# Full-size result buffer with one store semaphore, and fewer cross-engine waits in the GroupNorm-2 and output stages

A Trainium2 kernel in raw Bass, reviewed for correctness before it was run.

## The reference

~~~python
import numpy as np
import jax
import jax.numpy as jnp
def _softmax(x, axis=-1):
    return jax.nn.softmax(x, axis=axis)
def _gelu(x):
    return jax.nn.gelu(x, approximate=True)
def _silu(x):
    return jax.nn.silu(x)
def _sigmoid(x):
    return jax.nn.sigmoid(x)
def _layernorm(x, axis=-1, eps=1e-05):
    m = jnp.mean(x, axis=axis, keepdims=True)
    v = jnp.var(x, axis=axis, keepdims=True)
    return (x - m) / jnp.sqrt(v + eps)
def _scatter_add(tgt, idx, src, axis=0):
    return tgt.at[idx].add(src)
def _segment_sum(src, seg, n):
    return jax.ops.segment_sum(src, seg, n)
kernel_name = 'mk_conv_preact_d1_conv_nchw256_r4_664ca6'
def setup_inputs(seed: int=0):
    np.random.seed(seed)
    _w = jnp.asarray
    def _rec_inputs():
        import jax
        import jax.numpy as jnp
        _gk = jax.random.key(seed)
        x = -0.0003929 + 0.9999 * jax.random.normal(jax.random.fold_in(_gk, 1), (16, 64, 16, 16), jnp.float32)
        return x
    x = _rec_inputs()
    def _L0_conv_setup():
        import jax, jax.numpy as jnp
        import numpy as np
        HEADS = 8
        DIM_HEAD = 16
        DIM = 64
        HIDDEN = HEADS * DIM_HEAD
        EPS = 1e-05
        def group_norm(x, w, b, groups, eps=EPS):
            B, C, H, W = x.shape
            xg = x.reshape(B, groups, C // groups, H, W)
            mu = xg.mean(axis=(2, 3, 4), keepdims=True)
            var = xg.var(axis=(2, 3, 4), keepdims=True)
            xg = (xg - mu) * jax.lax.rsqrt(var + eps)
            x = xg.reshape(B, C, H, W)
            return x * w[None, :, None, None] + b[None, :, None, None]
        key = jax.random.key(seed)
        ks = jax.random.split(key, 4)
        B, H, W = (16, 16, 16)
        x = jax.random.normal(ks[0], (B, DIM, H, W), dtype=jnp.float32)
        qkv_w = jax.random.normal(ks[1], (3 * HIDDEN, DIM), dtype=jnp.float32) * 0.02
        qkv_b = jnp.zeros((3 * HIDDEN,), dtype=jnp.float32)
        out_w = jax.random.normal(ks[2], (DIM, HIDDEN), dtype=jnp.float32) * 0.02
        out_b = jnp.zeros((DIM,), dtype=jnp.float32)
        gn1_w = jnp.ones((DIM,), dtype=jnp.float32)
        gn1_b = jnp.zeros((DIM,), dtype=jnp.float32)
        gn2_w = jnp.ones((DIM,), dtype=jnp.float32)
        gn2_b = jnp.zeros((DIM,), dtype=jnp.float32)
        return {'x': x, 'gn1_w': gn1_w, 'gn1_b': gn1_b, 'qkv_w': qkv_w, 'qkv_b': qkv_b, 'out_w': out_w, 'out_b': out_b, 'gn2_w': gn2_w, 'gn2_b': gn2_b}
    _L0_conv_all = _L0_conv_setup()
    _L0_conv_in = {k: v for k, v in _L0_conv_all.items() if k in ('gn1_w', 'gn1_b', 'qkv_w', 'qkv_b', 'out_w', 'out_b', 'gn2_w', 'gn2_b')}
    del _L0_conv_all
    return {'x': x, 'L0_conv_gn1_w': _L0_conv_in['gn1_w'], 'L0_conv_gn1_b': _L0_conv_in['gn1_b'], 'L0_conv_qkv_w': _L0_conv_in['qkv_w'], 'L0_conv_qkv_b': _L0_conv_in['qkv_b'], 'L0_conv_out_w': _L0_conv_in['out_w'], 'L0_conv_out_b': _L0_conv_in['out_b'], 'L0_conv_gn2_w': _L0_conv_in['gn2_w'], 'L0_conv_gn2_b': _L0_conv_in['gn2_b']}
def reference(x, L0_conv_gn1_w, L0_conv_gn1_b, L0_conv_qkv_w, L0_conv_qkv_b, L0_conv_out_w, L0_conv_out_b, L0_conv_gn2_w, L0_conv_gn2_b):
    import jax
    import jax.numpy as jnp
    def _L0_conv_ref(x, gn1_w, gn1_b, qkv_w, qkv_b, out_w, out_b, gn2_w, gn2_b):
        import jax, jax.numpy as jnp
        import numpy as np
        HEADS = 8
        DIM_HEAD = 16
        DIM = 64
        HIDDEN = HEADS * DIM_HEAD
        EPS = 1e-05
        def group_norm(x, w, b, groups, eps=EPS):
            B, C, H, W = x.shape
            xg = x.reshape(B, groups, C // groups, H, W)
            mu = xg.mean(axis=(2, 3, 4), keepdims=True)
            var = xg.var(axis=(2, 3, 4), keepdims=True)
            xg = (xg - mu) * jax.lax.rsqrt(var + eps)
            x = xg.reshape(B, C, H, W)
            return x * w[None, :, None, None] + b[None, :, None, None]
        B, C, H, W = x.shape
        n = H * W
        scale = DIM_HEAD ** (-0.5)
        res = x
        xn = group_norm(x, gn1_w, gn1_b, 32)
        qkv = jnp.einsum('oc,bchw->bohw', qkv_w, xn) + qkv_b[None, :, None, None]
        q, k, v = jnp.split(qkv, 3, axis=1)
        q = q.reshape(B, HEADS, DIM_HEAD, n) * scale
        k = k.reshape(B, HEADS, DIM_HEAD, n)
        v = v.reshape(B, HEADS, DIM_HEAD, n)
        q_norm = jax.nn.softmax(q, axis=-1)
        k_norm = jax.nn.softmax(k, axis=-2)
        context = jnp.einsum('bhdn,bhen->bhde', k_norm, v)
        out = jnp.einsum('bhde,bhdn->bhen', context, q_norm)
        out = out.reshape(B, HIDDEN, H, W)
        out = jnp.einsum('oc,bchw->bohw', out_w, out) + out_b[None, :, None, None]
        out = group_norm(out, gn2_w, gn2_b, 1)
        return out + res
    def _gn(v, G=32, eps=1e-05):
        B_, C_, H_, W_ = v.shape
        g = v.reshape(B_, G, C_ // G, H_, W_)
        m = jnp.mean(g, axis=(2, 3, 4), keepdims=True)
        s = jnp.var(g, axis=(2, 3, 4), keepdims=True)
        return ((g - m) / jnp.sqrt(s + eps)).reshape(v.shape)
    def _ln_c(v, eps=1e-06):
        m = jnp.mean(v, axis=1, keepdims=True)
        s = jnp.var(v, axis=1, keepdims=True)
        return (v - m) / jnp.sqrt(s + eps)
    def _ln_t(v, eps=1e-05):
        m = jnp.mean(v, axis=-1, keepdims=True)
        s = jnp.var(v, axis=-1, keepdims=True)
        return (v - m) / jnp.sqrt(s + eps)
    def _to_tokens(v):
        B_, C_, H_, W_ = v.shape
        return v.reshape(B_, C_, H_ * W_).transpose(0, 2, 1)
    def _from_tokens(t, like):
        B_, C_, H_, W_ = like.shape
        return t.transpose(0, 2, 1).reshape(B_, C_, H_, W_)
    x = x + _L0_conv_ref(_gn(x), L0_conv_gn1_w, L0_conv_gn1_b, L0_conv_qkv_w, L0_conv_qkv_b, L0_conv_out_w, L0_conv_out_b, L0_conv_gn2_w, L0_conv_gn2_b)
    return x
_drawn_inputs = setup_inputs
def setup_inputs(seed=0):
    import zlib
    import numpy as np
    out = dict(_drawn_inputs(seed))
    spreads = {'L0_conv_gn1_w': (1.0, 0.6),
     'L0_conv_gn1_b': (0.0, 0.507),
     'L0_conv_qkv_b': (0.0, 0.1),
     'L0_conv_out_b': (0.0, 0.1),
     'L0_conv_gn2_w': (1.0, 0.2),
     'L0_conv_gn2_b': (0.0, 0.1)}
    factors = {'L0_conv_qkv_w': 3.233}
    for name, (base, spread) in spreads.items():
        noise = np.random.default_rng([zlib.crc32(name.encode()), seed]).standard_normal(out[name].shape)
        drawn = base * np.exp(spread * noise) if base else spread * noise
        out[name] = jnp.asarray(drawn.astype(out[name].dtype))
    for name, factor in factors.items():
        out[name] = (out[name] * factor).astype(out[name].dtype)
    return out
~~~

## The kernel before

This version passed the check below.

~~~python
import numpy as np
import concourse.bass as bass
import concourse.mybir as mybir
from contextlib import ExitStack
F32 = mybir.dt.float32
F32R = mybir.dt.float32r
ALU = mybir.AluOpType
ACT = mybir.ActivationFunctionType
AX = mybir.AxisListType
IMAGES, CHANNELS, SIDE = 16, 64, 16
PIX = SIDE * SIDE
HEADS, DIM = 8, 16
HIDDEN = HEADS * DIM
PAIRS = IMAGES // 2
P = 2 * CHANNELS
CHUNKS = PIX // 128
BLOCKS = 2 * CHUNKS
GROUPS = 32
GROUP_CH = CHANNELS // GROUPS
EPS = 1e-5
QSCALE = DIM ** -0.5
GROUPED = ((0, 1), (1, 3), (3, 5), (5, 8))
DIRECT = 2
DMA = 16
GN1_W, GN1_B, OUT_B, GN2_W, GN2_B, PARAMS = range(6)
CENTER, AVG_IMAGE, HEAD_MASK, MATRICES = range(4)
def attention_kernel(nc, x, params, weights, b_qkv, matrices, out):
    ctx = ExitStack()
    with ctx:
        def sb(name, shape, dt=F32):
            return ctx.enter_context(nc.sbuf_tensor(name, shape, dt))
        def sem(name):
            return ctx.enter_context(nc.semaphore(name))
        x_sb = sb("x_sb", [P, PAIRS, PIX])
        par_avg = sb("par_avg", [P, PARAMS + P])
        par, avg_group = par_avg[:, 0:PARAMS], par_avg[:, PARAMS:PARAMS + P]
        mats = sb("mats", [P, MATRICES, P])
        w_all = sb("w_all", [P, 3 * HIDDEN + CHANNELS])
        w_f, wo_sb = w_all[:, 0:3 * HIDDEN], w_all[:, 3 * HIDDEN:]
        w_hi = sb("w_hi", [P, 3 * HIDDEN], F32R)
        w_lo = sb("w_lo", [P, 3 * HIDDEN], F32R)
        brow = sb("brow", [P, 3 * HIDDEN])
        bsplit = sb("bsplit", [P, 3 * HIDDEN], F32R)
        ones = sb("ones", [P, 512], F32R)
        xstat = sb("xstat", [P, PAIRS, 6])
        xmv = sb("xmv", [P, PAIRS, 2])
        dev = sb("dev", [P, PAIRS])
        dev2 = sb("dev2", [P, PAIRS])
        gvar = sb("gvar", [P, PAIRS])
        pow_in = sb("pow_in", [P, PAIRS, 2])
        rstd = sb("rstd", [P, PAIRS, 2])
        minus_half = sb("minus_half", [P, 2 * PAIRS])
        coef_a = sb("coef_a", [P, PAIRS])
        mean_a = sb("mean_a", [P, PAIRS])
        coef_b = sb("coef_b", [P, PAIRS])
        coef_p = sb("coef_p", [P, PAIRS])
        mean_r = sb("mean_r", [P, PAIRS])
        rest0 = sb("rest0", [P, PAIRS])
        xn = sb("xn", [P, 2, PIX])
        split = sb("split", [P, 2, 2, PIX], F32R)
        xt = sb("xt", [P, 2, 2, PIX], F32R)
        kmx = sb("kmx", [128, BLOCKS * HEADS])
        ek = sb("ek", [128, 2, BLOCKS * HIDDEN])
        tree = sb("tree", [128, BLOCKS * HEADS, 8])
        tree2 = sb("tree2", [128, BLOCKS * HEADS, 4])
        tree3 = sb("tree3", [128, BLOCKS * HEADS, 2])
        ks = sb("ks", [128, 2, BLOCKS * HEADS])
        rks = sb("rks", [128, BLOCKS * HEADS])
        vs = sb("vs", [128, 2, BLOCKS * HIDDEN])
        nqmax = sb("nqmax", [HIDDEN, 2, 2])
        eq = sb("eq", [HIDDEN, 2, 2, PIX])
        qs = sb("qs", [HIDDEN, 2, 2])
        rq = sb("rq", [HIDDEN, 2, 2])
        ctxm = sb("ctxm", [HIDDEN, 2, HIDDEN])
        fold = sb("fold", [HIDDEN, 2, 2, CHANNELS])
        ostat = sb("ostat", [P, 6])
        omv = sb("omv", [P, 2, 2])
        cdev = sb("cdev", [P, 2])
        msq = sb("msq", [P, 2])
        ve = sb("ve", [P, 2])
        orstd = sb("orstd", [P, 2])
        obc = sb("obc", [P, 1])
        tm = sb("tm", [P, 2])
        tt = sb("tt", [P, 2, PIX])
        skip = sb("skip", [P, 2, PIX])
        res = sb("res", [P, 2, PIX])
        def bank(name, shape):
            return ctx.enter_context(nc.psum_tensor(name, shape, F32))
        kv_ps = [bank(f"kv_ps{u}", [128, BLOCKS, 2, HEADS, DIM]) for u in range(2)]
        q_ps = bank("q_ps", [128, 2, PIX])
        c_ps = bank("c_ps", [128, 512])
        o_ps = [bank(f"o_ps{u}", [128, 512]) for u in range(2)]
        MEAN, VAR = PIX, PIX + 1
        ctx_ps = c_ps[:, 0:2 * HIDDEN]
        fold_ps = c_ps[:, 2 * HIDDEN:2 * HIDDEN + 2 * CHANNELS]
        gavg_banks = (o_ps[0], o_ps[1]) * 2
        x_in = [sem(f"x_in{n}") for n in range(len(GROUPED))]
        par_in, mats_in, w_in, b_in = (sem(n) for n in ("par_in", "mats_in", "w_in", "b_in"))
        b_zero = sem("b_zero")
        ones_ready = sem("ones_ready")
        w_step = sem("w_step")
        w_ready = sem("w_ready")
        b_step = sem("b_step")
        b_ready = sem("b_ready")
        obc_done, obc_ready = sem("obc_done"), sem("obc_ready")
        xstat_ready, xmv_ready, gavg_done = sem("xstat_ready"), sem("xmv_ready"), sem("gavg_done")
        gn_step, pow_ready, rstd_ready = sem("gn_step"), sem("pow_ready"), sem("rstd_ready")
        coef_ready = sem("coef_ready")
        xn_ready, hi_ready, lo_ready = sem("xn_ready"), sem("hi_ready"), sem("lo_ready")
        xt_in = [sem(f"xt_in{u}") for u in range(2)]
        image1_done, kv_done, q_done = sem("image1_done"), sem("kv_done"), sem("q_done")
        kmax_ready, ksub_ready, kexp_ready = sem("kmax_ready"), sem("ksub_ready"), sem("kexp_ready")
        tree_step = sem("tree_step")
        ksum_ready, rks_ready, vs_ready = sem("ksum_ready"), sem("rks_ready"), sem("vs_ready")
        qmax_ready, qexp_ready, rq_ready = sem("qmax_ready"), sem("qexp_ready"), sem("rq_ready")
        ctx_done, ctxm_ready, fold_done, fold_ready = (
            sem("ctx_done"), sem("ctxm_ready"), sem("fold_done"), sem("fold_ready"))
        out_done, ostat_ready, omv_ready = sem("out_done"), sem("ostat_ready"), sem("omv_ready")
        cen_done, cdev_ready, msq_ready = sem("cen_done"), sem("cdev_ready"), sem("msq_ready")
        var_done, ve_ready, gn2_ready = sem("var_done"), sem("ve_ready"), sem("gn2_ready")
        tm_ready = sem("tm_ready")
        tt_ready, res_ready = sem("tt_ready"), sem("res_ready")
        stored = [sem(f"stored{u}") for u in range(2)]
        def at(j, u, lag):
            return 2 * j + u + lag, (u + lag) % 2, j + (u + lag) // 2
        def rows(image):
            return slice(image * CHANNELS, (image + 1) * CHANNELS)
        def there(p):
            return not isinstance(p, int) or 0 <= p < PAIRS
        def stacked(p):
            return not isinstance(p, int) or DIRECT <= p < PAIRS
        def wait(eng, semaphore, value):
            if not isinstance(value, int) or value > 0:
                eng.wait_ge(semaphore, value)
        def run_pipeline(eng, step, first, steady, last):
            a, b = steady if LOOPS else (last + 1, last + 1)
            for i in range(first, a):
                step(i // 2, i % 2)
            if b > a:
                with eng.Fori(a // 2, b // 2) as j:
                    for i in (a, a + 1):
                        step(j + (i // 2 - a // 2), i % 2)
            for i in range(b, last + 1):
                step(i // 2, i % 2)
        def group_of(p):
            return next(g for g, (a, b) in enumerate(GROUPED) if p < b) if isinstance(p, int) else len(GROUPED) - 1
        def of(tensor, p):
            return tensor[:, bass.ds(p, 1)]
        block = ctx.enter_context(nc.Block())
        @block.sync
        def _(sp):
            x_pair = x.rearrange("(p b) c n -> p (b c) n", b=2)
            o_pair = out.rearrange("(p b) c n -> p (b c) n", b=2)
            for n, (a, b) in enumerate(GROUPED):
                sp.dma_start(x_sb[:, a:b, :], x_pair[a:b].rearrange("p c n -> c p n")).then_inc(x_in[n], DMA)
            def stack(j, u):
                p, r, h = at(j, u, 2)
                if not stacked(p):
                    return
                wait(sp, hi_ready, p - 1)
                wait(sp, q_done, p - 1)
                for part in range(2):
                    if part:
                        wait(sp, lo_ready, p - 1)
                    for image in range(2):
                        sp.dma_start(xt[rows(part), r, image, :].bitcast(F32),
                                     split[rows(image), r, part, :].bitcast(F32)).then_inc(xt_in[r], DMA)
            def store(j, u):
                p, r, h = at(j, u, -3)
                if not there(p):
                    return
                wait(sp, res_ready, p + 1)
                sp.dma_start(o_pair[p], res[:, r, :]).then_inc(stored[r], DMA)
            def step(j, u):
                stack(j, u)
                store(j, u)
            run_pipeline(sp, step, 0, (4, 6), PAIRS + 2)
            for u in range(2):
                sp.wait_ge(stored[u], DMA * PAIRS // 2)
        @block.gpsimd
        def _(pool):
            nc.gpsimd.memset(brow[:], 0.0).then_inc(b_zero, 1)
            nc.gpsimd.memset(minus_half[:], -0.5)
            nc.gpsimd.memset(ones[:].bitcast(F32), 1.0).then_inc(ones_ready, 1)
            def group_rstd(g):
                a, b = GROUPED[g]
                pool.wait_ge(pow_ready, g + 1)
                nc.gpsimd.tensor_tensor(
                    rstd[:, a:b, :], pow_in[:, a:b, :],
                    minus_half[:, 2 * a:2 * b].rearrange("p (a t) -> p a t", t=2),
                    ALU.pow).then_inc(rstd_ready, 1)
            def low_part(j, u):
                p, r, h = at(j, u, 2)
                if not stacked(p):
                    return
                wait(pool, hi_ready, p - 1)
                nc.gpsimd.tensor_tensor(split[:, r, 1, :], xn[:, r, :], split[:, r, 0, :].bitcast(F32),
                                        ALU.subtract).then_inc(lo_ready, 1)
            def key_sums(j, u):
                p, r, h = at(j, u, 0)
                if not there(p) or (isinstance(p, int) and p == PAIRS - 1):
                    return
                wait(pool, kexp_ready, p + 1)
                wait(pool, tree_step, 3 * p)
                e = ek[:, r, :].rearrange("p (g d) -> p g d", d=DIM)
                nc.gpsimd.tensor_tensor(tree[:], e[:, :, 0:8], e[:, :, 8:16], ALU.add).then_inc(tree_step, 1)
                pool.wait_ge(tree_step, 3 * p + 1)
                nc.gpsimd.tensor_tensor(tree2[:], tree[:, :, 0:4], tree[:, :, 4:8],
                                        ALU.add).then_inc(tree_step, 1)
                pool.wait_ge(tree_step, 3 * p + 2)
                wait(pool, ksum_ready, p)
                nc.gpsimd.tensor_tensor(tree3[:], tree2[:, :, 0:2], tree2[:, :, 2:4],
                                        ALU.add).then_inc(tree_step, 1)
                pool.wait_ge(tree_step, 3 * p + 3)
                wait(pool, rks_ready, p - 1)
                nc.gpsimd.tensor_tensor(ks[:, r, :], tree3[:, :, 0], tree3[:, :, 1],
                                        ALU.add).then_inc(ksum_ready, 1)
            def gn2_scale(j, u):
                p, r, h = at(j, u, -3)
                if not there(p):
                    return
                wait(pool, ve_ready, p + 1)
                wait(pool, res_ready, p - 1)
                nc.gpsimd.tensor_tensor(orstd[:, r:r + 1], ve[:, r:r + 1], minus_half[:, 0:1],
                                        ALU.pow).then_inc(gn2_ready, 1)
            def step(j, u):
                low_part(j, u)
                gn2_scale(j, u)
                key_sums(j, u)
            pool.wait_ge(par_in, DMA)
            pool.wait_ge(ones_ready, 1)
            group_rstd(0)
            group_rstd(1)
            pool.wait_ge(w_step, 2)
            nc.gpsimd.tensor_tensor(w_lo[:], w_f, w_hi[:].bitcast(F32), ALU.subtract).then_inc(w_ready, 1)
            group_rstd(2)
            step(0, 0)
            group_rstd(3)
            run_pipeline(pool, step, 1, (4, 6), PAIRS + 2)
        @block.scalar
        def _(act):
            act.dma_start(par_avg[:], params).then_inc(par_in, DMA)
            act.dma_start(w_all[:], weights).then_inc(w_in, DMA)
            act.wait_ge(b_zero, 1)
            act.dma_start(brow[0:33:32, :], b_qkv).then_inc(b_in, DMA)
            act.dma_start(mats[:], matrices).then_inc(mats_in, DMA)
            act.preload_act_table(ACT.Exp)
            def split_weights():
                act.wait_ge(w_step, 1)
                nc.scalar.activation(w_hi[:], w_f[:], ACT.Copy).then_inc(w_step, 1)
            def affine(j, u):
                p, r, h = at(j, u, 3)
                if not there(p):
                    return
                wait(act, coef_ready, group_of(p) + 1)
                if stacked(p - 2):
                    wait(act, lo_ready, p - 3)
                else:
                    wait(act, q_done, p - 1)
                nc.scalar.activation(xn[:, r, :], x_sb[:, p, :], ACT.Identity, bias=of(coef_b, p),
                                     scale=of(coef_a, p)).then_inc(xn_ready, 1)
            def high_part(j, u):
                p, r, h = at(j, u, 3)
                if not stacked(p):
                    return
                wait(act, xn_ready, p + 1)
                wait(act, xt_in[r], 4 * DMA * (h - 1))
                nc.scalar.activation(split[:, r, 0, :], xn[:, r, :], ACT.Copy).then_inc(hi_ready, 1)
            def key_exp(j, u):
                p, r, h = at(j, u, 0)
                if not there(p):
                    return
                wait(act, ksub_ready, p + 1)
                nc.scalar.activation(ek[:, r, :], ek[:, r, :], ACT.Exp).then_inc(kexp_ready, 1)
            def query_exp(j, u):
                p, r, h = at(j, u, 0)
                if not there(p):
                    return
                wait(act, qmax_ready, p + 1)
                wait(act, out_done, p - 1)
                wait(act, rq_ready, p - 1)
                for image in range(2):
                    last = nc.scalar.activation(eq[:, r, image, :], q_ps[:, image, :], ACT.Exp,
                                                bias=nqmax[:, r, image:image + 1],
                                                accum_out=qs[:, r, image:image + 1])
                last.then_inc(qexp_ready, 1)
            def fold_copy(j, u):
                p, r, h = at(j, u, -1)
                if not there(p):
                    return
                wait(act, fold_done, p + 1)
                wait(act, rq_ready, p + 1)
                wait(act, out_done, p - 1)
                for image in range(2):
                    last = nc.scalar.activation(fold[:, r, image, :],
                                                fold_ps[:, image * CHANNELS:(image + 1) * CHANNELS],
                                                ACT.Copy, scale=rq[:, r, image:image + 1])
                last.then_inc(fold_ready, 1)
            def residual(j, u):
                p, r, h = at(j, u, -3)
                if not there(p):
                    return
                wait(act, coef_ready, group_of(p) + 1)
                wait(act, res_ready, p - 1)
                nc.scalar.activation(skip[:, r, :], x_sb[:, p, :], ACT.Identity, bias=of(rest0, p),
                                     scale=of(coef_p, p))
            def shift_output(j, u):
                p, r, h = at(j, u, -3)
                if not there(p):
                    return
                wait(act, ve_ready, p + 1)
                wait(act, tm_ready, p + 1)
                wait(act, res_ready, p - 1)
                nc.scalar.activation(tt[:, r, :], o_ps[r][:, 0:PIX], ACT.Identity,
                                     bias=tm[:, r:r + 1],
                                     scale=par[:, GN2_W:GN2_W + 1]).then_inc(tt_ready, 1)
            def step(j, u):
                residual(j, u)
                shift_output(j, u)
                key_exp(j, u)
                affine(j, u)
                query_exp(j, u)
                fold_copy(j, u)
                high_part(j, u)
            affine(-2, 1)
            split_weights()
            affine(-1, 0)
            affine(-1, 1)
            high_part(-1, 1)
            key_exp(0, 0)
            query_exp(0, 0)
            affine(0, 0)
            high_part(0, 0)
            run_pipeline(act, step, 1, (4, 6), PAIRS - 1)
            residual(4, 0)
            residual(4, 1)
            fold_copy(4, 0)
            shift_output(4, 0)
            shift_output(4, 1)
            residual(5, 0)
            shift_output(5, 0)
        @block.tensor
        def _(pe):
            def warm_up(count, bank=c_ps):
                to = bank[:] if bank is c_ps else bank[:, 0:2, :, :, :]
                for n in range(count):
                    nc.tensor.matmul(to, ones[:, 0:128], ones[:], start=True, stop=True, skip_group_check=True)
            def group_average(g):
                a, b = GROUPED[g]
                pe.wait_ge(xmv_ready, g + 1)
                wait(pe, coef_ready, g - 1)
                nc.tensor.matmul(gavg_banks[g][:, 0:2 * (b - a)], avg_group,
                                 xmv[:, a:b, :], start=True, stop=True).then_inc(gavg_done, 1)
            def keys_values(j, u):
                p, r, h = at(j, u, 1)
                if not stacked(p):
                    return
                wait(pe, xt_in[r], 4 * DMA * (h)   )
                wait(pe, vs_ready, p - 1)
                for image in range(2):
                    for chunk in range(CHUNKS):
                        nc.tensor.matmul(kv_ps[r][:, image * CHUNKS + chunk, :, :, :], ones[:, 0:128],
                                         bsplit[:, HIDDEN:3 * HIDDEN], start=(chunk == 0), stop=False,
                                         skip_group_check=True)
                    for chunk in range(CHUNKS):
                        pixels = xt[:, r, image, chunk * 128:(chunk + 1) * 128]
                        for w in (w_hi, w_lo):
                            ins = nc.tensor.matmul(kv_ps[r][:, image * CHUNKS + chunk, :, :, :], pixels,
                                                   w[:, HIDDEN:3 * HIDDEN], start=False,
                                                   stop=(chunk == CHUNKS - 1 and w is w_lo),
                                                   skip_group_check=True)
                ins.then_inc(kv_done, 1)
            def queries(j, u):
                p, r, h = at(j, u, 1)
                if not stacked(p):
                    return
                wait(pe, xt_in[r], 4 * DMA * (h)   )
                wait(pe, qexp_ready, p)
                nc.tensor.matmul(q_ps[:, :, :], bsplit[:, 0:HIDDEN],
                                 ones[:].rearrange("p (i n) -> p i n", i=2), start=True, stop=False,
                                 skip_group_check=True)
                for w in (w_hi, w_lo):
                    ins = nc.tensor.matmul(q_ps[:, :, :], w[:, 0:HIDDEN], xt[:, r, :, :], start=False,
                                           stop=(w is w_lo), skip_group_check=True)
                ins.then_inc(q_done, 1)
            def context(j, u):
                p, r, h = at(j, u, -1)
                if not there(p):
                    return
                wait(pe, vs_ready, p + 1)
                wait(pe, fold_ready, p)
                for blk in range(BLOCKS):
                    image, chunk = divmod(blk, CHUNKS)
                    cols = slice(blk * HIDDEN, (blk + 1) * HIDDEN)
                    ins = nc.tensor.matmul(ctx_ps[:, image * HIDDEN:(image + 1) * HIDDEN],
                                           vs[:, r, cols], ek[:, r, cols],
                                           start=(blk == 0), stop=(chunk == CHUNKS - 1), skip_group_check=True)
                ins.then_inc(ctx_done, 1)
            def folds(j, u):
                p, r, h = at(j, u, -1)
                if not there(p):
                    return
                wait(pe, ctxm_ready, p + 1)
                for image in range(2):
                    ins = nc.tensor.matmul(fold_ps[:, image * CHANNELS:(image + 1) * CHANNELS],
                                           ctxm[:, image, :], wo_sb[:], start=False, stop=True,
                                           skip_group_check=True)
                ins.then_inc(fold_done, 1)
            def outputs(j, u):
                p, r, h = at(j, u, -2)
                if not there(p):
                    return
                wait(pe, fold_ready, p + 1)
                wait(pe, tt_ready, p - 1)
                for image in range(2):
                    ins = nc.tensor.matmul(o_ps[r][image * CHANNELS:(image + 1) * CHANNELS, 0:PIX],
                                           fold[:, r, image, :], eq[:, r, image, :], start=True, stop=True)
                ins.then_inc(out_done, 1)
            def centre(j, u):
                p, r, h = at(j, u, -2)
                if not there(p):
                    return
                wait(pe, omv_ready, p + 1)
                nc.tensor.matmul(o_ps[r][:, MEAN:MEAN + 1], mats[:, CENTER, :], omv[:, r, 0:1],
                                 start=True, stop=True).then_inc(cen_done, 1)
            def variance(j, u):
                p, r, h = at(j, u, -3)
                if not there(p):
                    return
                wait(pe, msq_ready, p + 1)
                nc.tensor.matmul(o_ps[r][:, VAR:VAR + 1], mats[:, AVG_IMAGE, :], msq[:, r:r + 1],
                                 start=True, stop=True).then_inc(var_done, 1)
            def step(j, u):
                variance(j, u)
                outputs(j, u)
                context(j, u)
                keys_values(j, u)
                folds(j, u)
                centre(j, u)
                queries(j, u)
            def direct_keys_values(p):
                pe.wait_ge(xn_ready, p + 1)
                pe.wait_ge(w_step, 1)
                for image in (1, 0):
                    for chunk in range(CHUNKS):
                        ins = nc.tensor.matmul(kv_ps[p][:, image * CHUNKS + chunk, :, :, :],
                                               xn[rows(image), p, chunk * 128:(chunk + 1) * 128],
                                               w_f[rows(image), HIDDEN:3 * HIDDEN], start=(chunk == 0),
                                               stop=False, skip_group_check=True)
                    if image == 1:
                        ins.then_inc(image1_done, 1)
            def direct_bias(p):
                pe.wait_ge(b_ready, 1)
                for blk in range(BLOCKS):
                    if blk == CHUNKS:
                        pe.wait_ge(image1_done, 2 * p + 1)
                    ins = nc.tensor.matmul(kv_ps[p][:, blk, :, :, :], ones[:, 0:128],
                                           bsplit[:, HIDDEN:3 * HIDDEN], start=False,
                                           stop=(blk % CHUNKS == CHUNKS - 1), skip_group_check=True)
                ins.then_inc(kv_done, 1)
            def direct_queries_1(p):
                wait(pe, qexp_ready, p)
                nc.tensor.matmul(q_ps[:, 1, :], w_f[rows(1), 0:HIDDEN], xn[rows(1), p, :],
                                 start=True, stop=False, skip_group_check=True).then_inc(image1_done, 1)
            def direct_queries_0(p):
                pe.wait_ge(image1_done, 2 * p + 2)
                nc.tensor.matmul(q_ps[:, 0, :], w_f[rows(0), 0:HIDDEN], xn[rows(0), p, :],
                                 start=False, stop=False, skip_group_check=True)
                nc.tensor.matmul(q_ps[:, :, :], bsplit[:, 0:HIDDEN],
                                 ones[:].rearrange("p (i n) -> p i n", i=2), start=False, stop=True,
                                 skip_group_check=True).then_inc(q_done, 1)
            pe.wait_ge(ones_ready, 1)
            warm_up(WARM[0])
            pe.wait_ge(par_in, DMA)
            group_average(0)
            warm_up(WARM[1])
            group_average(1)
            warm_up(WARM[5])
            direct_keys_values(0)
            direct_queries_1(0)
            direct_bias(0)
            direct_queries_0(0)
            group_average(2)
            warm_up(WARM[2])
            direct_keys_values(1)
            direct_bias(1)
            warm_up(WARM[3])
            direct_queries_1(1)
            direct_queries_0(1)
            group_average(3)
            pe.wait_ge(mats_in, DMA)
            pe.wait_ge(coef_ready, 3)
            nc.tensor.matmul(o_ps[0][:, 0:1], mats[:, CENTER, :], par[:, OUT_B:OUT_B + 1],
                             start=True, stop=True).then_inc(obc_done, 1)
            warm_up(WARM[4])
            pe.wait_ge(w_ready, 1)
            step(0, 1)
            pe.wait_ge(coef_ready, len(GROUPED))
            pe.wait_ge(obc_ready, 1)
            run_pipeline(pe, step, 2, (3, 7), PAIRS - 2)
            outputs(3, 1)
            variance(3, 1)
            context(3, 1)
            folds(3, 1)
            outputs(4, 0)
            context(4, 0)
            centre(3, 1)
            centre(4, 0)
            folds(4, 0)
            variance(4, 0)
            variance(4, 1)
            outputs(4, 1)
            centre(4, 1)
            variance(5, 0)
        @block.vector
        def _(dve):
            def raw_stats(g, first, last):
                dve.wait_ge(x_in[g], DMA)
                for p in range(first, last):
                    nc.vector.bn_stats(xstat[:, p, :], x_sb[:, p, :]).then_inc(xstat_ready, 1)
            def channel_moments(g):
                a, b = GROUPED[g]
                for p in range(a, b):
                    dve.wait_ge(xstat_ready, p + 1)
                    ins = nc.vector.bn_aggr(xmv[:, p, :], xstat[:, p, :])
                ins.then_inc(xmv_ready, 1)
            def group_variance(g):
                a, b = GROUPED[g]
                avg = gavg_banks[g][:, 0:2 * (b - a)].rearrange("p (a t) -> p a t", t=2)
                s = GN_STEPS * g
                dve.wait_ge(gavg_done, g + 1)
                nc.vector.tensor_tensor(dev[:, a:b], xmv[:, a:b, 0], avg[:, :, 0],
                                        ALU.subtract).then_inc(gn_step, 1)
                dve.wait_ge(gn_step, s + 1)
                nc.vector.tensor_tensor(dev2[:, a:b], dev[:, a:b], dev[:, a:b], ALU.mult).then_inc(gn_step, 1)
                dve.wait_ge(gn_step, s + 2)
                nc.vector.tensor_tensor(gvar[:, a:b], dev2[:, a:b], avg[:, :, 1], ALU.add).then_inc(gn_step, 1)
                dve.wait_ge(gn_step, s + 3)
                nc.vector.tensor_scalar(pow_in[:, a:b, 0], gvar[:, a:b], EPS, None, ALU.add)
                nc.vector.tensor_scalar(pow_in[:, a:b, 1], gvar[:, a:b], 1.0 + EPS, EPS * EPS,
                                        ALU.mult, ALU.add).then_inc(pow_ready, 1)
            def group_coefficients(g):
                a, b = GROUPED[g]
                avg = gavg_banks[g][:, 0:2 * (b - a)].rearrange("p (a t) -> p a t", t=2)
                s = GN_STEPS * g
                dve.wait_ge(rstd_ready, g + 1)
                dve.wait_ge(par_in, DMA)
                nc.vector.tensor_scalar(coef_a[:, a:b], rstd[:, a:b, 1], par[:, GN1_W:GN1_W + 1], None,
                                        ALU.mult).then_inc(gn_step, 1)
                nc.vector.tensor_scalar(coef_p[:, a:b], rstd[:, a:b, 0], 1.0, None, ALU.add)
                nc.vector.tensor_tensor(mean_r[:, a:b], rstd[:, a:b, 0], avg[:, :, 0],
                                        ALU.mult).then_inc(gn_step, 1)
                dve.wait_ge(gn_step, s + 5)
                nc.vector.tensor_tensor(mean_a[:, a:b], coef_a[:, a:b], avg[:, :, 0],
                                        ALU.mult).then_inc(gn_step, 1)
                nc.vector.tensor_scalar(rest0[:, a:b], mean_r[:, a:b], -1.0, par[:, GN2_B:GN2_B + 1],
                                        ALU.mult, ALU.add)
                dve.wait_ge(gn_step, s + 6)
                nc.vector.tensor_scalar(coef_b[:, a:b], mean_a[:, a:b], -1.0, par[:, GN1_B:GN1_B + 1],
                                        ALU.mult, ALU.add).then_inc(coef_ready, 1)
            def prepare_weights():
                dve.wait_ge(w_in, DMA)
                nc.vector.tensor_scalar(w_f[:, 0:HIDDEN], w_f[:, 0:HIDDEN], QSCALE, None,
                                        ALU.mult).then_inc(w_step, 1)
            def scale_bias():
                dve.wait_ge(b_in, DMA)
                nc.vector.tensor_scalar(brow[:, 0:HIDDEN], brow[:, 0:HIDDEN], QSCALE, None,
                                        ALU.mult).then_inc(b_step, 1)
            def bias_high():
                dve.wait_ge(b_step, 1)
                nc.vector.tensor_copy(bsplit[:], brow[:]).then_inc(b_step, 1)
            def bias_low():
                dve.wait_ge(b_step, 2)
                nc.vector.tensor_tensor(bsplit[32:33, :], brow[32:33, :], bsplit[32:33, :].bitcast(F32),
                                        ALU.subtract).then_inc(b_ready, 1)
            def keys_of(r):
                return kv_ps[r][:, :, 0, :, :]
            def values_of(r):
                return kv_ps[r][:, :, 1, :, :]
            def per_head(t):
                return t.rearrange("p (b g d) -> p b g d", b=BLOCKS, g=HEADS)
            def spread(t):
                return t.rearrange("p (b g) -> p b g", b=BLOCKS).unsqueeze(3).broadcast_to(
                    [128, BLOCKS, HEADS, DIM])
            def key_max(j, u):
                p, r, h = at(j, u, 0)
                if not there(p):
                    return
                wait(dve, kv_done, p + 1)
                wait(dve, ksub_ready, p)
                nc.vector.tensor_reduce(kmx[:], keys_of(r), AX.X, ALU.max).then_inc(kmax_ready, 1)
            def key_shift(j, u):
                p, r, h = at(j, u, 0)
                if not there(p):
                    return
                wait(dve, kmax_ready, p + 1)
                wait(dve, ctx_done, p - 1)
                nc.vector.tensor_tensor(per_head(ek[:, r, :]), keys_of(r), spread(kmx[:]),
                                        ALU.subtract).then_inc(ksub_ready, 1)
            def query_max(j, u):
                p, r, h = at(j, u, 0)
                if not there(p):
                    return
                wait(dve, q_done, p + 1)
                nc.vector.tensor_reduce(nqmax[:, r, :], q_ps[:, :, :], AX.X, ALU.max,
                                        negate=True).then_inc(qmax_ready, 1)
            def key_norm(j, u):
                p, r, h = at(j, u, -1)
                if not there(p):
                    return
                wait(dve, ksum_ready, p + 1)
                wait(dve, vs_ready, p)
                nc.vector.reciprocal(rks[:], ks[:, r, :]).then_inc(rks_ready, 1)
            def last_key_sums():
                p = PAIRS - 1
                dve.wait_ge(kexp_ready, p + 1)
                dve.wait_ge(rks_ready, p - 1)
                nc.vector.tensor_reduce(ks[:, p % 2, :], ek[:, p % 2, :].rearrange("p (g d) -> p g d", d=DIM),
                                        AX.X, ALU.add).then_inc(ksum_ready, 1)
            def scale_values(j, u):
                p, r, h = at(j, u, -1)
                if not there(p):
                    return
                wait(dve, rks_ready, p + 1)
                wait(dve, ctx_done, p - 1)
                nc.vector.tensor_tensor(per_head(vs[:, r, :]), values_of(r), spread(rks[:]),
                                        ALU.mult).then_inc(vs_ready, 1)
            def mask_context(j, u):
                p, r, h = at(j, u, -1)
                if not there(p):
                    return
                wait(dve, qexp_ready, p + 1)
                wait(dve, fold_ready, p - 1)
                nc.vector.reciprocal(rq[:, r, :], qs[:, r, :]).then_inc(rq_ready, 1)
                wait(dve, ctx_done, p + 1)
                wait(dve, fold_done, p)
                nc.vector.tensor_tensor(ctxm[:], ctx_ps.rearrange("p (i d) -> p i d", i=2),
                                        mats[:, HEAD_MASK, :].unsqueeze(1).broadcast_to([P, 2, HIDDEN]),
                                        ALU.mult).then_inc(ctxm_ready, 1)
            def output_stats(j, u):
                p, r, h = at(j, u, -2)
                if not there(p):
                    return
                wait(dve, out_done, p + 1)
                wait(dve, omv_ready, p)
                nc.vector.bn_stats(ostat[:], o_ps[r][:, 0:PIX]).then_inc(ostat_ready, 1)
            def output_moments_waits(j, u):
                p, r, h = at(j, u, -2)
                if not there(p):
                    return
                wait(dve, tm_ready, p - 1)
                wait(dve, ostat_ready, p + 1)
            def output_moments(j, u):
                p, r, h = at(j, u, -2)
                if not there(p):
                    return
                nc.vector.bn_aggr(omv[:, r, :], ostat[:]).then_inc(omv_ready, 1)
            def deviation(j, u):
                p, r, h = at(j, u, -3)
                if not there(p):
                    return
                wait(dve, obc_ready, 1)
                wait(dve, cen_done, p + 1)
                nc.vector.tensor_tensor(cdev[:, r:r + 1], o_ps[r][:, MEAN:MEAN + 1], obc[:],
                                        ALU.add).then_inc(cdev_ready, 1)
            def squared_deviation(j, u):
                p, r, h = at(j, u, -3)
                if not there(p):
                    return
                wait(dve, cdev_ready, p + 1)
                nc.vector.scalar_tensor_tensor(out=msq[:, r:r + 1], in0=cdev[:, r:r + 1],
                                               scalar=cdev[:, r:r + 1], in1=omv[:, r, 1:2],
                                               op0=ALU.mult, op1=ALU.add).then_inc(msq_ready, 1)
                nc.vector.scalar_tensor_tensor(out=tm[:, r:r + 1], in0=cdev[:, r:r + 1],
                                               scalar=omv[:, r, 0:1], in1=par[:, GN2_W:GN2_W + 1],
                                               op0=ALU.subtract, op1=ALU.mult).then_inc(tm_ready, 1)
            def variance_eps(j, u):
                p, r, h = at(j, u, -3)
                if not there(p):
                    return
                wait(dve, var_done, p + 1)
                nc.vector.tensor_scalar(ve[:, r:r + 1], o_ps[r][:, VAR:VAR + 1], EPS, None, ALU.add).then_inc(ve_ready, 1)
            def finish_waits(j, u):
                p, r, h = at(j, u, -3)
                if not there(p):
                    return
                wait(dve, tt_ready, p + 1)
                wait(dve, gn2_ready, p + 1)
                wait(dve, stored[r], DMA * h)
            def finish(j, u):
                p, r, h = at(j, u, -3)
                if not there(p):
                    return
                nc.vector.scalar_tensor_tensor(out=res[:, r, :], in0=tt[:, r, :], scalar=orstd[:, r:r + 1],
                                               in1=skip[:, r, :], op0=ALU.mult,
                                               op1=ALU.add).then_inc(res_ready, 1)
            def step(j, u):
                key_max(j, u)
                deviation(j, u)
                key_norm(j, u)
                squared_deviation(j, u)
                scale_values(j, u)
                variance_eps(j, u)
                key_shift(j, u)
                query_max(j, u)
                output_stats(j, u)
                mask_context(j, u)
                finish_waits(j, u)
                output_moments_waits(j, u)
                finish(j, u)
                output_moments(j, u)
            raw_stats(0, 0, 1)
            channel_moments(0)
            group_variance(0)
            prepare_weights()
            raw_stats(1, 1, 3)
            channel_moments(1)
            group_coefficients(0)
            group_variance(1)
            scale_bias()
            bias_high()
            bias_low()
            group_coefficients(1)
            raw_stats(2, 3, 5)
            channel_moments(2)
            key_max(0, 0)
            group_variance(2)
            key_shift(0, 0)
            query_max(0, 0)
            group_coefficients(2)
            raw_stats(3, 5, 8)
            channel_moments(3)
            key_max(0, 1)
            key_norm(0, 1)
            group_variance(3)
            scale_values(0, 1)
            key_shift(0, 1)
            query_max(0, 1)
            dve.wait_ge(obc_done, 1)
            nc.vector.tensor_copy(obc[:], o_ps[0][:, 0:1]).then_inc(obc_ready, 1)
            mask_context(0, 1)
            group_coefficients(3)
            run_pipeline(dve, step, 2, (3, 7), PAIRS - 2)
            key_max(3, 1)
            deviation(3, 1)
            key_norm(3, 1)
            squared_deviation(3, 1)
            scale_values(3, 1)
            variance_eps(3, 1)
            key_shift(3, 1)
            query_max(3, 1)
            mask_context(3, 1)
            last_key_sums()
            output_stats(3, 1)
            output_moments_waits(3, 1)
            key_norm(4, 0)
            output_moments(3, 1)
            scale_values(4, 0)
            output_stats(4, 0)
            output_moments_waits(4, 0)
            output_moments(4, 0)
            finish_waits(3, 1)
            finish(3, 1)
            mask_context(4, 0)
            deviation(4, 0)
            deviation(4, 1)
            squared_deviation(4, 0)
            squared_deviation(4, 1)
            variance_eps(4, 0)
            variance_eps(4, 1)
            finish_waits(4, 0)
            finish(4, 0)
            output_stats(4, 1)
            output_moments_waits(4, 1)
            output_moments(4, 1)
            finish_waits(4, 1)
            finish(4, 1)
            deviation(5, 0)
            squared_deviation(5, 0)
            variance_eps(5, 0)
            finish_waits(5, 0)
            finish(5, 0)
GN_STEPS = 6
LOOPS = True
WARM = (5, 6, 2, 2, 4, 2)
def kernel(**inputs):
    import concourse.bacc as bacc
    from concourse.bass_utils import run_bass_kernel_spmd
    arr = {k: np.ascontiguousarray(v) for k, v in inputs.items()}
    names = ("gn1_w", "gn1_b", "out_b", "gn2_w", "gn2_b")
    params = np.stack([np.concatenate([arr["L0_conv_" + n]] * 2) for n in names], axis=1)
    c = np.arange(P)
    group = (c[:, None] // GROUP_CH == c[None, :] // GROUP_CH) / GROUP_CH
    image = (c[:, None] // CHANNELS == c[None, :] // CHANNELS) / CHANNELS
    heads = c[:, None] // DIM == c[None, :] // DIM
    matrices = np.stack([np.eye(P) - image, image, heads], axis=1).astype(np.float32)
    data = {
        "x": arr["x"].reshape(IMAGES, CHANNELS, PIX),
        "params": np.concatenate([params, group.astype(np.float32)], axis=1),
        "weights": np.concatenate([np.concatenate([arr["L0_conv_qkv_w"].T] * 2), arr["L0_conv_out_w"].T], axis=1),
        "b_qkv": np.stack([arr["L0_conv_qkv_b"]] * 2),
        "matrices": matrices,
    }
    nc = bacc.Bacc("TRN2", target_bir_lowering=False, num_devices=1)
    args = [nc.dram_tensor(n + "_dram", a.shape, mybir.dt.from_np(a.dtype), kind="ExternalInput").ap()
            for n, a in data.items()]
    out = nc.dram_tensor("out_dram", (IMAGES, CHANNELS, PIX), F32, kind="ExternalOutput").ap()
    attention_kernel(nc, *args, out)
    r = run_bass_kernel_spmd(nc, [{n + "_dram": a for n, a in data.items()}], core_ids=[0])
    return r.results[0]["out_dram"].reshape(IMAGES, CHANNELS, SIDE, SIDE)
~~~

## The change

The result tile `res` gets one slot per image pair instead of two, so the finishing vector instruction never has to wait for an earlier store, and one semaphore `stored` counts all eight stores. With that in place, several waits are dropped because another wait is meant to imply them: `res_ready` in `gn2_scale`, `residual` and `shift_output`, `tt_ready` in `outputs`, and `tm_ready` in `output_moments_waits`. The aim is fewer sequencer instructions and fewer stalls on each engine, with the arithmetic unchanged.

~~~diff
--- before.py
+++ after.py
@@ -82,9 +82,9 @@
         obc = sb("obc", [P, 1])
         tm = sb("tm", [P, 2])
         tt = sb("tt", [P, 2, PIX])
         skip = sb("skip", [P, 2, PIX])
-        res = sb("res", [P, 2, PIX])
+        res = sb("res", [P, PAIRS, PIX])
         def bank(name, shape):
             return ctx.enter_context(nc.psum_tensor(name, shape, F32))
         kv_ps = [bank(f"kv_ps{u}", [128, BLOCKS, 2, HEADS, DIM]) for u in range(2)]
         q_ps = bank("q_ps", [128, 2, PIX])
@@ -119,9 +119,9 @@
         cen_done, cdev_ready, msq_ready = sem("cen_done"), sem("cdev_ready"), sem("msq_ready")
         var_done, ve_ready, gn2_ready = sem("var_done"), sem("ve_ready"), sem("gn2_ready")
         tm_ready = sem("tm_ready")
         tt_ready, res_ready = sem("tt_ready"), sem("res_ready")
-        stored = [sem(f"stored{u}") for u in range(2)]
+        stored = sem("stored")
         def at(j, u, lag):
             return 2 * j + u + lag, (u + lag) % 2, j + (u + lag) // 2
         def rows(image):
             return slice(image * CHANNELS, (image + 1) * CHANNELS)
@@ -169,15 +169,14 @@
                 p, r, h = at(j, u, -3)
                 if not there(p):
                     return
                 wait(sp, res_ready, p + 1)
-                sp.dma_start(o_pair[p], res[:, r, :]).then_inc(stored[r], DMA)
+                sp.dma_start(o_pair[p], res[:, p, :]).then_inc(stored, DMA)
             def step(j, u):
                 stack(j, u)
                 store(j, u)
             run_pipeline(sp, step, 0, (4, 6), PAIRS + 2)
-            for u in range(2):
-                sp.wait_ge(stored[u], DMA * PAIRS // 2)
+            sp.wait_ge(stored, DMA * PAIRS)
         @block.gpsimd
         def _(pool):
             nc.gpsimd.memset(brow[:], 0.0).then_inc(b_zero, 1)
             nc.gpsimd.memset(minus_half[:], -0.5)
@@ -219,9 +218,8 @@
                 p, r, h = at(j, u, -3)
                 if not there(p):
                     return
                 wait(pool, ve_ready, p + 1)
-                wait(pool, res_ready, p - 1)
                 nc.gpsimd.tensor_tensor(orstd[:, r:r + 1], ve[:, r:r + 1], minus_half[:, 0:1],
                                         ALU.pow).then_inc(gn2_ready, 1)
             def step(j, u):
                 low_part(j, u)
@@ -300,18 +298,16 @@
                 p, r, h = at(j, u, -3)
                 if not there(p):
                     return
                 wait(act, coef_ready, group_of(p) + 1)
-                wait(act, res_ready, p - 1)
                 nc.scalar.activation(skip[:, r, :], x_sb[:, p, :], ACT.Identity, bias=of(rest0, p),
                                      scale=of(coef_p, p))
             def shift_output(j, u):
                 p, r, h = at(j, u, -3)
                 if not there(p):
                     return
                 wait(act, ve_ready, p + 1)
                 wait(act, tm_ready, p + 1)
-                wait(act, res_ready, p - 1)
                 nc.scalar.activation(tt[:, r, :], o_ps[r][:, 0:PIX], ACT.Identity,
                                      bias=tm[:, r:r + 1],
                                      scale=par[:, GN2_W:GN2_W + 1]).then_inc(tt_ready, 1)
             def step(j, u):
@@ -410,9 +406,8 @@
                 p, r, h = at(j, u, -2)
                 if not there(p):
                     return
                 wait(pe, fold_ready, p + 1)
-                wait(pe, tt_ready, p - 1)
                 for image in range(2):
                     ins = nc.tensor.matmul(o_ps[r][image * CHANNELS:(image + 1) * CHANNELS, 0:PIX],
                                            fold[:, r, image, :], eq[:, r, image, :], start=True, stop=True)
                 ins.then_inc(out_done, 1)
@@ -647,9 +642,8 @@
             def output_moments_waits(j, u):
                 p, r, h = at(j, u, -2)
                 if not there(p):
                     return
-                wait(dve, tm_ready, p - 1)
                 wait(dve, ostat_ready, p + 1)
             def output_moments(j, u):
                 p, r, h = at(j, u, -2)
                 if not there(p):
@@ -685,14 +679,13 @@
                 if not there(p):
                     return
                 wait(dve, tt_ready, p + 1)
                 wait(dve, gn2_ready, p + 1)
-                wait(dve, stored[r], DMA * h)
             def finish(j, u):
                 p, r, h = at(j, u, -3)
                 if not there(p):
                     return
-                nc.vector.scalar_tensor_tensor(out=res[:, r, :], in0=tt[:, r, :], scalar=orstd[:, r:r + 1],
+                nc.vector.scalar_tensor_tensor(out=res[:, p, :], in0=tt[:, r, :], scalar=orstd[:, r:r + 1],
                                                in1=skip[:, r, :], op0=ALU.mult,
                                                op1=ALU.add).then_inc(res_ready, 1)
             def step(j, u):
                 key_max(j, u)
~~~

## The check

The check is the build for the chip, then a run in the instruction-level simulator with its race detector on. The run must end, and the outputs must be finite and agree with the reference within bounds. The ways it can end:

A. it passes
B. a data race: two accesses to the same memory (SBUF, PSUM or DRAM) that nothing orders, a PSUM bank conflict among them
C. a semaphore race: a wait that different increments can meet, or an increment or clear that is not ordered with a wait and can change what the wait sees
D. deadlock or hang: instructions wait on each other for ever, whether the build finds the cycle, the simulator stops, or the run times out
E. NaN or inf turns up in an output or on the way
F. wrong values: finite, but they differ from the reference by more than the check allows
G. a read of memory that was never written or still holds another tile's data, or an access out of bounds
H. the build refuses the kernel: no space, an operand or instruction that the hardware rules do not allow, or a check of the builder such as low-precision accumulation
I. the chip stops the program with an error

## The review, before the run

**Rule used.** An increment on a compute instruction covers the compute issued earlier on that engine. The passing version relies on this: `skip` and `coef_p` carry no increment of their own. Each wait dropped as implied is therefore safe here only if a remaining wait leads back to the protected access itself or to a compute instruction issued after it on its engine. The hand-written tails must be checked apart from `step`, because their order differs.

**`res` and `stored`.** Each `res[:, p, :]` is written once and stored after `res_ready >= p + 1`. Eight stores of 16 meet `DMA * PAIRS` = 128, and there is no intermediate wait. `res` grows from 2 KiB to 8 KiB per partition, and the total stays far below capacity. In the vector loop p runs over 0..3, which is in range.

**`orstd` (Pool writes, `finish(p-2)` reads).** `ve_ready >= p + 1` comes from `variance_eps(p)`. For p = 2..7, `finish(p-2)` precedes it in the vector program, tail included. Safe.

**`tt` (ACT writes, `finish(p-2)` reads).** The same `ve_ready` argument holds, tail included. Safe.

**`omv` (vector writes, `squared_deviation(p-2)` reads).**
- In steady state `finish_waits(p-2)` waits for `tt_ready`, which follows `tm_ready`.
- For pair 6, `key_norm(4, 0)` waits for `vs_ready >= 7`. That is `scale_values(6)`, issued after `squared_deviation(4)`.
- For pair 7, `finish_waits(5)` covers it. Safe.

**`skip` (ACT `residual(p)` writes, vector `finish(p-2)` reads).**
- In `step`, the preceding `shift_output(p-1)` waits for `variance_eps(p-1)`, which is issued after `finish(p-2)`. That is sound through pair 5.
- The scalar tail is `residual(4, 0)`, `residual(4, 1)`, `fold_copy(4, 0)`, which is pairs 5, 6 and 7. `residual(6)` overwrites `skip[:, 0, :]`, which `finish(4)` reads.
- The latest ACT waits before it are `ve_ready >= 5`, `tm_ready >= 5`, `ksub_ready >= 8`, `qmax_ready >= 8`, `out_done >= 6`, `fold_done >= 7`, `rq_ready >= 7` and `coef_ready >= 4`. All of them come from work that does not follow `finish(4)`.
- In fact `finish(4)` sits behind `output_stats(6)`, which needs `outputs(6)`, which needs `fold_ready >= 7` from ACT's `fold_copy(6)`. After that `fold_copy`, ACT runs only `residual(5)` and then `residual(6)`. The overwrite very likely lands before the read, so pair 4 would get pair 6's residual.
- The dropped `wait(act, res_ready, p - 1)`, value 5 here, was the only ordering.
- `residual(7)` against `finish(5)` is open too. `shift_output(6)` waits for `variance_eps(6)`, which the vector tail issues before `finish(5)`.

**`o_ps` (PE `outputs(p)` writes, ACT `shift_output(p-2)` reads).**
- In `step`, `fold_copy(p)` follows `shift_output(p-2)` on ACT, so `fold_ready` implies it. Pairs 5 and 6 also hold.
- For pair 7 the scalar tail issues `fold_copy(4, 0)` before `shift_output(4, 0)`. `fold_ready >= 8` then says nothing about `shift_output(5)`.
- PE's last other waits are `msq_ready >= 6` and `>= 7`, both met before `variance_eps(5)` runs. `outputs(7)` can write `o_ps[1]` while the vector engine reads its VAR column and ACT reads columns 0..255.
- The Trainium skill's PSUM page says any two engines on one bank and quadrant at once collide. This is therefore a bank conflict as well as an overwrite.

**Other effects.** Fewer waits cannot create a cycle, and the remaining increments are unchanged, so a deadlock is very unlikely. Numerics and dtypes are untouched. The stale-data paths yield finite numbers, so NaN is not expected. Wrong values would follow if nothing stopped the run, but the race detector sees the unordered accesses first.

**Least trusted place:** `residual(4, 1)` in the scalar tail, then `outputs(4, 1)` in the tensor tail.

A 3%, B 91%, C 1%, D 1%, E 0.5%, F 2%, G 0.5%, H 0.5%, I 0.5%.

Forecast: B

## The result

The version failed with a data race.

~~~text
RaceCondition: Single-core race (core 0)
WRITE(skip) without proper synchronization with prior op WRITE(skip) which is Activation instruction #61, but this WRITE is only synchronized with Activation instructions through #60.
Prior Instruction I-396 : ACT Activation wait:S[coef_ready]>=3 out=[dt.float32@skip_set:[[512, 128], [1, 256]]] in=[dt.float32@x_sb_set+1024:[[2048, 128], [1, 256]], dt.float32@rest0_set+4:[[8, 128], [1, 1]], dt.float32@coef_p_set+4:[[8, 128], [1, 1]], 0] func=ActivationFunctionType.Identity 
Current Instruction I-415 : ACT Activation wait:S[coef_ready]>=4 out=[dt.float32@skip_set:[[512, 128], [1, 256]]] in=[dt.float32@x_sb_set+1536:[[2048, 128], [1, 256]], dt.float32@rest0_set+6:[[8, 128], [1, 1]], dt.float32@coef_p_set+6:[[8, 128], [1, 1]], 0] func=ActivationFunctionType.Identity 
~~~

## The repair

A later version passed the same check. Against the failing version:

~~~diff
--- before.py
+++ after.py
@@ -82,7 +82,7 @@
         obc = sb("obc", [P, 1])
         tm = sb("tm", [P, 2])
         tt = sb("tt", [P, 2, PIX])
-        skip = sb("skip", [P, 2, PIX])
+        skip = sb("skip", [P, PAIRS, PIX])
         res = sb("res", [P, PAIRS, PIX])
         def bank(name, shape):
             return ctx.enter_context(nc.psum_tensor(name, shape, F32))
@@ -299,7 +299,7 @@
                 if not there(p):
                     return
                 wait(act, coef_ready, group_of(p) + 1)
-                nc.scalar.activation(skip[:, r, :], x_sb[:, p, :], ACT.Identity, bias=of(rest0, p),
+                nc.scalar.activation(skip[:, p, :], x_sb[:, p, :], ACT.Identity, bias=of(rest0, p),
                                      scale=of(coef_p, p))
             def shift_output(j, u):
                 p, r, h = at(j, u, -3)
@@ -504,6 +504,7 @@
             folds(4, 0)
             variance(4, 0)
             variance(4, 1)
+            pe.wait_ge(tt_ready, PAIRS - 2)
             outputs(4, 1)
             centre(4, 1)
             variance(5, 0)
@@ -685,7 +686,7 @@
                 if not there(p):
                     return
                 nc.vector.scalar_tensor_tensor(out=res[:, p, :], in0=tt[:, r, :], scalar=orstd[:, r:r + 1],
-                                               in1=skip[:, r, :], op0=ALU.mult,
+                                               in1=skip[:, p, :], op0=ALU.mult,
                                                op1=ALU.add).then_inc(res_ready, 1)
             def step(j, u):
                 key_max(j, u)
~~~

## Which parts matter

Each of these was run through the same check:

- only the part of the repair at lines 302 to 302 (from `nc.scalar.activation(skip[:, r, :], x_sb[:, p, :], ACT.Identity, bias=`) of the failing version: was refused by the build ("IndexError: index 2 for dimension 1 is out of range [0, 2) for [128, 2, 256]. Note bass does not support negative indexing. /   line 330, in _: run_pipeline(act, step, 1, (4, 6), PAIRS - 1) /   line 142, in run_pipeline: step(j + (i // 2 - a // 2), i % 2)")
- only the part of the repair at lines 688 to 688 (from `in1=skip[:, r, :], op0=ALU.mult,`) of the failing version: was refused by the build ("IndexError: For AP AP { tensor: Py(0x7feb0d302660), offset: Int(0), ap: BoxedI64Pairs([[512, 128], [256, 2], [1, 256]]), const_val: None, runtime_checks: RuntimeChecks(None), dep_tracking_offset: None }, index RuntimeValue(val=BinaryOp(left=RuntimeValue(val=BinaryOp(left=RuntimeValue(val=RegisterHandles(handles=(RegisterHandle(name="DVE_DVE_run_pipeline_fori_863_i_snap_866", engine=DVE),)), min_val=1, max_val=2, guaranteed_mod_val=0, out_of_modulus=1), right=RuntimeValue(val=2, min_val=2, max_val=2, guaranteed_mod_val=0, out_of_modulus=2), op=mult), min_")
- the repair without its part at lines 85 to 85 (from `skip = sb("skip", [P, 2, PIX])`) of the failing version: was refused by the build ("IndexError: index 2 for dimension 1 is out of range [0, 2) for [128, 2, 256]. Note bass does not support negative indexing. /   line 330, in _: run_pipeline(act, step, 1, (4, 6), PAIRS - 1) /   line 142, in run_pipeline: step(j + (i // 2 - a // 2), i % 2)")
- the repair without its part at lines 302 to 302 (from `nc.scalar.activation(skip[:, r, :], x_sb[:, p, :], ACT.Identity, bias=`) of the failing version: read memory that it had not written, or went out of bounds ("RuntimeError: Attempt to read data for sbuf tensor skip (id: 55) accessed memory that's uninitialized")
- the repair without its part at lines 507 to 507 (from `outputs(4, 1)`) of the failing version: failed with a data race ("PsumBankConflict: PSUM bank conflict (core 0): PE WRITE(o_ps1) and the earlier DVE READ(o_ps1) both use PSUM bank 7, partitions 0-31, and nothing orders them: the earlier instruction is DVE instruction #168 and engine PE is only synchronized with DVE instructions through #166. Two engines may not access one 2048-byte PSUM bank within the same 32-partition quadrant at the same time, reads included and whether or not their bytes overlap (here partitions 0-127 on DVE and 0-63 on PE): the bank is one single-ported RAM per partition and the hardware does not ")
- the repair without its part at lines 688 to 688 (from `in1=skip[:, r, :], op0=ALU.mult,`) of the failing version: gave wrong values ("output 0 (16, 64, 16, 16): relative error 1.063e+00 (under 2e-2 is asked for); farthest at (14, 21, 9, 4): 5.166155815124512 for -7.515076160430908")

## Why

**Which writes collide.** The message names two writes of `skip` by ACT. The first reads `x_sb_set+1024` and waits `coef_ready>=3`. With rows of 256 elements that is pair 4, which lies in group 2. The second reads `x_sb_set+1536` and waits `coef_ready>=4`, which is pair 6. Both use slot `skip[:, 0, :]`, because `r` is pair modulo two. In the scalar program pair 4 comes from the last `step` of `run_pipeline(act, step, 1, (4, 6), PAIRS - 1)` (i = 7, 7 - 3 = 4). Pair 6 comes from the tail call `residual(4, 1)` (9 - 3 = 6).

**Why nothing orders them.** ACT issues, in order:
- `fold_copy` for pair 5
- `residual` and `shift_output` for pair 4
- `key_exp` and `query_exp` for pair 7
- `fold_copy` for pair 6
- `residual` for pair 5
- `residual` for pair 6

The waits that ACT passes on this stretch prove no ACT instruction later than `fold_copy` for pair 5 complete. For example, `query_exp` for pair 7 waits `out_done` 6. The PE reaches that only after `fold_ready` 6, which is set by `fold_copy` for pair 5. That is the instruction just before the pair-4 residual, and it fits "only synchronized with Activation instructions through #60" against a prior #61.

**What the deleted wait did.** `wait(act, res_ready, p - 1)` with p = 6 waited for `res_ready` 5, which is `finish` for pair 4. That instruction waits `tt_ready` 5, which is `shift_output` for pair 4, issued after the pair-4 residual. One wait therefore ordered both the earlier write and the vector engine's read of the slot.

In `step` the deletion does no harm. `shift_output(p-1)` precedes `residual(p)`, and its `ve_ready` comes from `variance_eps(p-1)`, which the vector engine issues after `finish(p-2)`. The scalar tail issues two residuals in a row with no `shift_output` between them, so that chain is missing there.

**The second fault.** Deleting `wait(pe, tt_ready, p - 1)` in `outputs` left pair 7 open. The scalar tail issues `fold_copy(4, 0)` (pair 7) before `shift_output(4, 0)` (pair 5), so `fold_ready` 8 does not show that `o_ps[1]` has been read. The repair without line 507 fails with a `PsumBankConflict` on `o_ps1`: DVE instruction #168, with PE synchronised through #166. The vector tail fits these numbers. The PE's last wait on a vector-engine semaphore is `msq_ready` 7; after that increment comes the `tm` write for pair 6, then `variance_eps` for pair 5, which reads `o_ps[1]`.

**The repair.** Lines 85, 302 and 688 form one change: `skip` gets a slot per pair, so no slot is written twice. This cures the reuse and does not merely silence the check. `finish(p)` still waits `tt_ready` p + 1, and every `shift_output(p)` follows `residual(p)` on ACT. The three lines must go together:
- 302 alone, 688 alone, and the repair without 85 were refused by the build.
- Without 302, unwritten slots are read.
- Without 688, `finish` reads slots 0 and 1 for every pair, and values are wrong.

`pe.wait_ge(tt_ready, PAIRS - 2)` waits for `tt_ready` 6, which is `shift_output` for pair 5. That instruction itself waited `ve_ready` 6, so ACT's read and the vector engine's last read of `o_ps[1]` for pair 5 are done. It cures the second fault.

**What was not at fault.** The wider `res`, the single `stored`, and the deletions in `gn2_scale`, `shift_output` and `output_moments_waits` all remain in the passing version.

**Not settled.** The run stopped at the write-write pair, so the race with `finish` for pair 4, and the one between `residual(7)` and `finish` for pair 5, were not reported. Putting the `res_ready` wait back in `residual` together with line 507 should be another repair (not run).

## On a chip

Probably yes. By the code, `finish` for pair 4 could read pair 6's `skip` and give wrong values, while the two ACT writes alone would leave the same final data if they land in issue order; no chip run is shown. For the second fault, the Trainium skill's PSUM page says that two engines on one bank and quadrant at the same time raise a collision error, with colliding reads mostly returning wrong data.

## The review in hindsight

The review was right in letter and place. The deciding step was to check the hand-written scalar tail apart from `step`: "The dropped `wait(act, res_ready, p - 1)`, value 5 here, was the only ordering." Its second suspicion, `outputs(4, 1)` against the vector engine's read of the VAR column in `o_ps[1]`, was borne out by the run of the repair without line 507.

One real gap is that it paired `residual(6)` only with the read in `finish(4)`. The tool reported `residual(6)` against the earlier write by `residual(4)`, both on ACT. The review did not ask whether two writes of one slot by the same engine are ordered. The same list of waits it gave would have answered that, since none of them proves the pair-4 residual complete.

## What to carry to other kernels

When a wait is deleted because another wait implies it, redo the proof for every hand-written prologue and tail, since a chain that holds in the steady step can break where calls are reordered. For each reused slot, check the previous write as well as the previous read: this race detector can also ask for order between two writes by one engine, as here on ACT. For PSUM, check every reader of the bank on every engine, small columns included, before the next matmul writes it.
